# Shorter tail for the last batch: divide, high/low split and output projection done in halves across ScalarE, VectorE and TensorE, plus a shorter warm-up loop

A Trainium2 kernel in raw Bass, reviewed for correctness before it was run.

## The reference

~~~python
import numpy as np
import jax
import jax.numpy as jnp
def _softmax(x, axis=-1):
    return jax.nn.softmax(x, axis=axis)
def _gelu(x):
    return jax.nn.gelu(x, approximate=True)
def _silu(x):
    return jax.nn.silu(x)
def _sigmoid(x):
    return jax.nn.sigmoid(x)
def _layernorm(x, axis=-1, eps=1e-05):
    m = jnp.mean(x, axis=axis, keepdims=True)
    v = jnp.var(x, axis=axis, keepdims=True)
    return (x - m) / jnp.sqrt(v + eps)
def _scatter_add(tgt, idx, src, axis=0):
    return tgt.at[idx].add(src)
def _segment_sum(src, seg, n):
    return jax.ops.segment_sum(src, seg, n)
kernel_name = 'mk_adj_preln_d1_adj_r2_1a02b4'
def setup_inputs(seed: int=0):
    np.random.seed(seed)
    _w = jnp.asarray
    def _rec_inputs():
        import jax
        import jax.numpy as jnp
        _gk = jax.random.key(seed)
        x = -0.0002928 + 1 * jax.random.normal(jax.random.fold_in(_gk, 1), (16, 512, 256), jnp.float32)
        _a = jax.random.bernoulli(jax.random.fold_in(_gk, 2), 0.03125, (512, 512))
        _a = jnp.logical_or(_a, jnp.swapaxes(_a, -1, -2))
        _a = jnp.logical_or(_a, jnp.eye(512, dtype=bool))
        _af = _a.astype(jnp.float32)
        adj = _af
        return (x, adj)
    x, adj = _rec_inputs()
    def _L0_gnn_setup():
        import jax, jax.numpy as jnp
        import numpy as np
        B, N, D, H = (4, 1024, 256, 8)
        HD = D // H
        key = jax.random.key(seed)
        ks = jax.random.split(key, 10)
        x = jax.random.normal(ks[0], (B, N, D), dtype=jnp.float32)
        adj = (jax.random.uniform(ks[1], (N, N)) < 0.1).astype(jnp.float32)
        s = 1.0 / np.sqrt(D)
        Wq = jax.random.normal(ks[2], (D, D), dtype=jnp.float32) * s
        Wk = jax.random.normal(ks[3], (D, D), dtype=jnp.float32) * s
        Wv = jax.random.normal(ks[4], (D, D), dtype=jnp.float32) * s
        Wo = jax.random.normal(ks[5], (D, D), dtype=jnp.float32) * s
        bq = jnp.zeros((D,), jnp.float32)
        bk = jnp.zeros((D,), jnp.float32)
        bv = jnp.zeros((D,), jnp.float32)
        bo = jnp.zeros((D,), jnp.float32)
        return {'x': x, 'adj': adj, 'Wq': Wq, 'bq': bq, 'Wk': Wk, 'bk': bk, 'Wv': Wv, 'bv': bv, 'Wo': Wo, 'bo': bo}
    _L0_gnn_all = _L0_gnn_setup()
    _L0_gnn_in = {k: v for k, v in _L0_gnn_all.items() if k in ('Wq', 'bq', 'Wk', 'bk', 'Wv', 'bv', 'Wo', 'bo')}
    del _L0_gnn_all
    return {'x': x, 'adj': adj, 'L0_gnn_Wq': _L0_gnn_in['Wq'], 'L0_gnn_bq': _L0_gnn_in['bq'], 'L0_gnn_Wk': _L0_gnn_in['Wk'], 'L0_gnn_bk': _L0_gnn_in['bk'], 'L0_gnn_Wv': _L0_gnn_in['Wv'], 'L0_gnn_bv': _L0_gnn_in['bv'], 'L0_gnn_Wo': _L0_gnn_in['Wo'], 'L0_gnn_bo': _L0_gnn_in['bo']}
def reference(x, adj, L0_gnn_Wq, L0_gnn_bq, L0_gnn_Wk, L0_gnn_bk, L0_gnn_Wv, L0_gnn_bv, L0_gnn_Wo, L0_gnn_bo):
    import jax
    import jax.numpy as jnp
    def _L0_gnn_ref(x, adj, Wq, bq, Wk, bk, Wv, bv, Wo, bo):
        import jax, jax.numpy as jnp
        import numpy as np
        B, N, D, H = (4, 1024, 256, 8)
        HD = D // H
        b, n, d = x.shape
        q = (x @ Wq + bq).reshape(b, n, H, HD)
        k = (x @ Wk + bk).reshape(b, n, H, HD)
        v = (x @ Wv + bv).reshape(b, n, H, HD)
        scores = jnp.einsum('bqhd,bkhd->bhqk', q, k) / jnp.sqrt(jnp.float32(HD))
        scores = scores + (1.0 - adj)[None, None, :, :] * -1000000000.0
        attn = jax.nn.softmax(scores, axis=-1)
        out = jnp.einsum('bhqk,bkhd->bqhd', attn, v).reshape(b, n, d)
        return out @ Wo + bo
    h = jnp.maximum(_layernorm(x, axis=-1), 0.0)
    x = x + _L0_gnn_ref(h, adj, L0_gnn_Wq, L0_gnn_bq, L0_gnn_Wk, L0_gnn_bk, L0_gnn_Wv, L0_gnn_bv, L0_gnn_Wo, L0_gnn_bo)
    return x
_drawn_inputs = setup_inputs
def setup_inputs(seed=0):
    import zlib
    import numpy as np
    out = dict(_drawn_inputs(seed))
    spreads = {'L0_gnn_bq': (0.0, 0.8),
     'L0_gnn_bk': (0.0, 0.8),
     'L0_gnn_bv': (0.0, 0.1),
     'L0_gnn_bo': (0.0, 0.1)}
    factors = {}
    for name, (base, spread) in spreads.items():
        noise = np.random.default_rng([zlib.crc32(name.encode()), seed]).standard_normal(out[name].shape)
        drawn = base * np.exp(spread * noise) if base else spread * noise
        out[name] = jnp.asarray(drawn.astype(out[name].dtype))
    for name, factor in factors.items():
        out[name] = (out[name] * factor).astype(out[name].dtype)
    return out
~~~

## The kernel before

This version passed the check below.

~~~python
from contextlib import ExitStack
import concourse.bass as bass
from concourse import mybir
ALU = mybir.AluOpType
ACT = mybir.ActivationFunctionType
F32 = mybir.dt.float32
F32R = mybir.dt.float32r
P = 128
HEADS = 8
GROUP = 4
EPS = 1e-5
STACKED = 4 * 16
BIG = 1e9
HUGE = 3.0e38
SCORES_AHEAD = 3
MASK_AHEAD = 3
EXP_AHEAD = 2
SCORE_BANKS = 3
RING = 4
DVE_TURNED = 3
WARMING = 32
MISC = 2
MIX_AT = (1, 2, 3, 4)
RECIP_1, TURN_H, Q_0, K_0, OUT_0, OUT_1, RECIP_0, Q_1, K_1, V_0, V_1 = 0, (1, 2), 3, 4, 5, 6, 7, 8, 9, 10, 11
RECIP_AT = (20, 2)
TURN_H_AT = (4, 5)
Q_AT = ((8, 9, 10), (21, 22, 23))
K_AT = ((11, 12, 13), (24, 25, 26))
OUT_AT = ((14, 15, 16), (17, 18, 19))
V_AT = ((27, 28, 28), (29, 30, 30))
STATS_AT = (0, 0)
VARIANCE_AT = 0
NORMAL_AT = 3
INVERT_AT = (15, 31)
DIVIDE_AT = (22, 5)
ATTN_HI_AT = (24, 7)
def graph_attention(nc, x, adj, wq, bq, wk, bk, wv, bv, wo, bo, out):
    NB, N, D = x.shape
    HD = D // HEADS
    R = N // P
    C = D // P
    TILES = HEADS * R
    GRAINS = TILES // GROUP
    GT = GROUP * R
    SCALE = float(HD) ** -0.5
    assert HD == 32 and R == 4 and C == 2 and GROUP * HD == P and NB % 2 == 0
    x_rows = x.rearrange("b (p r) d -> b p r d", r=R)
    out_rows = out.rearrange("b (p r) d -> b p r d", r=R)
    with ExitStack() as ctx:
        def sb(name, shape, dt=F32):
            return ctx.enter_context(nc.sbuf_tensor(name, shape, dt))
        def psum(name, shape):
            return ctx.enter_context(nc.psum_tensor(name, shape, F32))
        def sem(name):
            return ctx.enter_context(nc.semaphore(name))
        ident = sb("ident", [P, P])
        minus_half = sb("minus_half", [P, R])
        mask = sb("mask", [P, R, N])
        w_q, w_k, w_v, w_o = (sb(n, [P, 2, C, D], F32R) for n in ("w_q", "w_k", "w_v", "w_o"))
        bias_q = sb("bias_q", [P, C])
        bias_qs = sb("bias_qs", [P, C])
        bias_k = sb("bias_k", [P, C])
        bias_v = sb("bias_v", [P, D])
        bias_o = sb("bias_o", [P, D])
        x_in = sb("x_in", [P, R, D])
        residual = sb("residual", [P, 2, R, D])
        bn = sb("bn", [P, R, 6])
        meanvar = sb("meanvar", [P, R, 2])
        variance = sb("variance", [P, R])
        rstd = sb("rstd", [P, R])
        h = sb("h", [P, R, D])
        hT = sb("hT", [P, 2, C, N], F32R)
        full = sb("full", [P, 2, N])
        split = sb("split", [P, C, 4, N], F32R)
        stack = sb("stack", [P, 2, HEADS, 2, N], F32R)
        v = sb("v", [P, 2, R, D])
        masked = sb("masked", [P, RING, N])
        negmax = sb("negmax", [P, TILES])
        probs = sb("probs", [P, RING, N])
        sums = sb("sums", [P, 2, TILES])
        probsT = sb("probsT", [P, 4, GROUP, R, P])
        adj_in = probsT[:, 3].rearrange("p j k q -> p (j k q)").rearrange("p (r n) -> p r n", r=R)
        w_in = probsT[:, 2, 0:2].rearrange("p j k q -> p (j k q)").rearrange("p (i c d) -> p i c d", i=2, c=C)
        recip = sb("recip", [P, GT])
        recip_wide = sb("recip_wide", [P, R, GROUP, HD])
        recipT = sb("recipT", [P, N])
        attn_full = sb("attn_full", [P, 2, N])
        attnT = sb("attnT", [P, 2, 2, N], F32R)
        ps_scores = psum("ps_scores", [P, SCORE_BANKS, N])
        ps_turned = psum("ps_turned", [P, 2, R, P])
        ps_mixed = psum("ps_mixed", [P, R, P])
        ps_misc = psum("ps_misc", [P, MISC, N])
        w_loaded = [sem(f"w_loaded{i}") for i in range(4)]
        bias_loaded = sem("bias_loaded")
        ident_made, bias_scaled, mask_made = sem("ident_made"), sem("bias_scaled"), sem("mask_made")
        x_loaded = sem("x_loaded")
        bn_made, meanvar_made = sem("bn_made"), sem("meanvar_made")
        variance_made, rstd_made = sem("variance_made"), sem("rstd_made")
        h_made, residual_made = sem("h_made"), sem("residual_made")
        hT_ready, hT_hi_made, hT_lo_made = sem("hT_ready"), sem("hT_hi_made"), sem("hT_lo_made")
        qk_ready, full_made, hi_made, split_made = sem("qk_ready"), sem("full_made"), sem("hi_made"), sem("split_made")
        stacked = [sem(f"stacked{head}") for head in range(HEADS)]
        v_ready, v_made = sem("v_ready"), sem("v_made")
        scores_ready, masked_made, probs_made = sem("scores_ready"), sem("masked_made"), sem("probs_made")
        turned, turned_out_act, turned_out_dve = sem("turned"), sem("turned_out_act"), sem("turned_out_dve")
        mixed = sem("mixed")
        recip_made, recip_spread, w_hi_made, w_split = sem("recip_made"), sem("recip_spread"), sem("w_hi_made"), sem("w_split")
        recipT_ready, recipT_made = sem("recipT_ready"), sem("recipT_made")
        divided, attn_hi_made, attn_lo_made = sem("divided"), sem("attn_hi_made"), sem("attn_lo_made")
        out_ready, y_made = sem("out_ready"), sem("y_made")
        y_stored = [sem(f"y_stored{i}") for i in range(2)]
        def bank(place):
            return ps_misc[:, place % MISC]
        def last_in_bank(w):
            return (TILES - 1 - w % SCORE_BANKS) // SCORE_BANKS * SCORE_BANKS + w % SCORE_BANKS
        def row_tiles(ap):
            return ap.rearrange("p (r d) -> p r d", r=2)
        block = ctx.enter_context(nc.Block())
        def slots(eng, slot):
            slot(0, 0, True, False)
            with eng.Fori(0, NB // 2 - 1) as i:
                slot(i * 2 + 1, 1, False, False)
                slot(i * 2 + 2, 0, False, False)
            slot(NB - 1, 1, False, True)
        @block.sync
        def _(sp):
            def load_x(b):
                sp.dma_start(x_in[:], x_rows[b]).then_inc(x_loaded, 16)
            def load_x_when_free(b):
                sp.wait_ge(residual_made, b)
                sp.nop(nofuse=True)
                sp.wait_ge(h_made, b)
                sp.nop(nofuse=True)
                load_x(b)
            def stack_half(b, par, c):
                sp.wait_ge(split_made, b * 4 + 2 * c + 2)
                sp.nop(nofuse=True)
                for j in range(GROUP):
                    for s, q_part, k_part in ((0, 0, 2), (1, 0, 3), (2, 1, 2), (3, 1, 3)):
                        src = split[HD * j:HD * j + HD, c, q_part:k_part + 1:k_part - q_part, :]
                        sp.dma_start(stack[HD * s:HD * s + HD, par, GROUP * c + j].bitcast(F32),
                                     src.bitcast(F32)).then_inc(stacked[GROUP * c + j], 16)
            def store(b, par, half):
                sp.wait_ge(y_made, b * 2 + half + 1)
                sp.nop(nofuse=True)
                sp.dma_start(out_rows[b][:, 2 * half:2 * half + 2, :],
                             residual[:, par, 2 * half:2 * half + 2, :]).then_inc(y_stored[half], 16)
            def slot(b, par, first, last, load=True):
                if not last:
                    if not first:
                        sp.wait_ge(scores_ready, b * TILES)
                        sp.nop(nofuse=True)
                    stack_half(b + 1, 1 - par, 0)
                if not first:
                    store(b - 1, 1 - par, 0)
                    store(b - 1, 1 - par, 1)
                if not last:
                    if load:
                        load_x_when_free(b + 2)
                    stack_half(b + 1, 1 - par, 1)
            load_x(0)
            sp.dma_start(w_in[:, 0], wq.rearrange("(c p) n -> p c n", p=P)).then_inc(w_loaded[0], 16)
            sp.dma_start(w_in[:, 1], wk.rearrange("(c p) n -> p c n", p=P)).then_inc(w_loaded[1], 16)
            for i, src in enumerate((wv, wo)):
                sp.wait_ge(w_split, i + 1)
                sp.dma_start(w_in[:, i], src.rearrange("(c p) n -> p c n", p=P)).then_inc(w_loaded[2 + i], 16)
            load_x_when_free(1)
            stack_half(0, 0, 0)
            stack_half(0, 0, 1)
            slot(0, 0, True, False)
            with sp.Fori(0, NB // 2 - 2) as i:
                slot(i * 2 + 1, 1, False, False)
                slot(i * 2 + 2, 0, False, False)
            slot(NB - 3, 1, False, False)
            slot(NB - 2, 0, False, False, load=False)
            slot(NB - 1, 1, False, True)
            store(NB - 1, 1, 0)
            store(NB - 1, 1, 1)
            sp.wait_ge(y_stored[0], 16 * NB)
            sp.wait_ge(y_stored[1], 16 * NB)
        @block.gpsimd
        def _(pool):
            def inverse_deviation(b):
                pool.wait_ge(meanvar_made, b * R + R)
                if not isinstance(b, int) or b > 0:
                    pool.wait_ge(h_made, b)
                pool.nop(nofuse=True)
                pool.tensor_scalar(variance[:], meanvar[:, :, 1], EPS, None, ALU.add).then_inc(variance_made, 1)
                pool.wait_ge(variance_made, b + 1)
                pool.tensor_tensor(rstd[:], variance[:], minus_half[:], ALU.pow).then_inc(rstd_made, 1)
            def add_residual(b, par, fresh):
                pool.wait_ge(x_loaded, b * 16 + 16)
                if not fresh:
                    pool.wait_ge(y_stored[0], b * 16 - 16)
                    pool.wait_ge(y_stored[1], b * 16 - 16)
                pool.tensor_tensor(residual[:, par], x_in[:], bias_o[:].unsqueeze(1).to_broadcast([P, R, D]),
                                   ALU.add).then_inc(residual_made, 1)
            def lo_part(b, c, i):
                pool.wait_ge(hi_made, b * 4 + 2 * c + i + 1)
                pool.tensor_tensor(split[:, c, 2 * i + 1], full[:, i], split[:, c, 2 * i].bitcast(F32),
                                   ALU.subtract).then_inc(split_made, 1)
            def attn_lo(b, g):
                pool.wait_ge(attn_hi_made, b * 2 + g + 1)
                if not isinstance(b, int) or b > 0:
                    pool.wait_ge(out_ready, b * 2)
                pool.tensor_tensor(attnT[:, 1, g], attn_full[:, g], attnT[:, 0, g].bitcast(F32),
                                   ALU.subtract).then_inc(attn_lo_made, 1)
            def slot(b, par, first, last):
                if not last:
                    inverse_deviation(b + 1)
                if not first:
                    attn_lo(b - 1, 1)
                if not last:
                    lo_part(b + 1, 0, 0)
                    lo_part(b + 1, 0, 1)
                    add_residual(b + 1, 1 - par, first)
                attn_lo(b, 0)
                if not last:
                    lo_part(b + 1, 1, 0)
                    lo_part(b + 1, 1, 1)
            pool.memset(ident[:], 0.0).then_inc(ident_made, 1)
            pool.memset(minus_half[:], -0.5).then_inc(ident_made, 1)
            pool.wait_ge(ident_made, 2)
            pool.affine_select(out=ident[:], in_=ident[:], compare_op=ALU.not_equal, fill=1.0, base=0,
                               pattern=[[-1, P]], channel_multiplier=1).then_inc(ident_made, 1)
            inverse_deviation(0)
            pool.wait_ge(bias_loaded, 80)
            pool.tensor_scalar(bias_qs[:], bias_q[:], SCALE, None, ALU.mult).then_inc(bias_scaled, 1)
            add_residual(0, 0, True)
            slots(pool, slot)
            attn_lo(NB - 1, 1)
        @block.scalar
        def _(act):
            def exponentials(b, par, u):
                t = b * TILES + u
                w = u % TILES
                act.wait_ge(masked_made, t + 1)
                if not isinstance(b, int) or t >= RING:
                    act.wait_ge(turned, t + 1 - RING)
                act.activation(probs[:, w % RING], masked[:, w % RING], ACT.Exp, scale=-1.0,
                               bias=negmax[:, w:w + 1],
                               accum_out=sums[:, par, w:w + 1]).then_inc(probs_made, 1)
            def take_turned(b, u, first):
                grain, j = u // GROUP, u % GROUP
                act.wait_ge(turned, b * TILES + u + 1)
                if not first or grain >= 4:
                    act.wait_ge(mixed, b * (GRAINS // 2) + grain // 2 - 1)
                act.copy(probsT[:, grain % 4, j], ps_turned[:, u % 2]).then_inc(turned_out_act, 1)
            def hT_hi(b, c):
                act.wait_ge(hT_ready, b * C + c + 1)
                act.activation(hT[:, 0, c], bank(TURN_H[c]), ACT.Relu).then_inc(hT_hi_made, 1)
            def take_qk(b, c, i, fresh):
                act.wait_ge(qk_ready, b * 4 + 2 * c + i + 1)
                if not fresh:
                    act.wait_ge(split_made, b * 4 + 2 * c + i - 1)
                if i == 0:
                    act.activation(full[:, 0], bank((Q_0, Q_1)[c]), ACT.Identity, scale=SCALE,
                                   bias=bias_qs[:, c:c + 1]).then_inc(full_made, 1)
                else:
                    act.activation(full[:, 1], bank((K_0, K_1)[c]), ACT.Identity,
                                   bias=bias_k[:, c:c + 1]).then_inc(full_made, 1)
            def take_recipT(b, g, fresh):
                act.wait_ge(recipT_ready, b * 2 + g + 1)
                if not fresh:
                    act.wait_ge(divided, b * 2 + g)
                act.copy(recipT[:], bank((RECIP_0, RECIP_1)[g])).then_inc(recipT_made, 1)
            def attn_hi(b, g):
                act.wait_ge(divided, b * 2 + g + 1)
                if not isinstance(b, int) or b > 0:
                    act.wait_ge(out_ready, b * 2)
                act.copy(attnT[:, 0, g], attn_full[:, g]).then_inc(attn_hi_made, 1)
            def slot(b, par, first, last):
                for u in range(TILES):
                    ahead = u + EXP_AHEAD
                    if not last or ahead < TILES:
                        exponentials(b, par ^ (ahead >= TILES), ahead)
                    if u % GROUP != DVE_TURNED:
                        take_turned(b, u, first)
                    if not first:
                        if u == RECIP_AT[1] + 1:
                            take_recipT(b - 1, 1, False)
                        if u == ATTN_HI_AT[1]:
                            attn_hi(b - 1, 1)
                    if u == RECIP_AT[0] + 1:
                        take_recipT(b, 0, first)
                    if u == ATTN_HI_AT[0]:
                        attn_hi(b, 0)
                    if not last:
                        for c in range(C):
                            if u == TURN_H_AT[c] + 1:
                                hT_hi(b + 1, c)
                            if u == Q_AT[c][-1] + 1:
                                take_qk(b + 1, c, 0, False)
                            if u == K_AT[c][-1] + 1:
                                take_qk(b + 1, c, 1, False)
            act.dma_start(bias_q[:], bq.rearrange("(c p) -> p c", p=P),
                          allow_slow_non_contiguous=True).then_inc(bias_loaded, 16)
            act.dma_start(bias_k[:], bk.rearrange("(c p) -> p c", p=P),
                          allow_slow_non_contiguous=True).then_inc(bias_loaded, 16)
            act.dma_start(bias_v[:], bv.unsqueeze(0).to_broadcast([P, D])).then_inc(bias_loaded, 16)
            act.dma_start(bias_o[:], bo.unsqueeze(0).to_broadcast([P, D])).then_inc(bias_loaded, 16)
            act.dma_start(adj_in[:], adj.rearrange("(p r) k -> p r k", r=R)).then_inc(bias_loaded, 16)
            hT_hi(0, 0)
            hT_hi(0, 1)
            act.wait_ge(bias_scaled, 1)
            act.wait_ge(bias_loaded, 80)
            for c in range(C):
                take_qk(0, c, 0, c == 0)
                take_qk(0, c, 1, c == 0)
            for u in range(EXP_AHEAD):
                exponentials(0, 0, u)
            slots(act, slot)
            take_recipT(NB - 1, 1, False)
            attn_hi(NB - 1, 1)
        @block.vector
        def _(dve):
            def statistics(b, rows):
                if rows[0] == 0:
                    dve.wait_ge(x_loaded, b * 16 + 16)
                for r in rows:
                    dve.bn_stats(bn[:, r], x_in[:, r]).then_inc(bn_made, 1)
            def mean_and_variance(b):
                dve.wait_ge(bn_made, b * R + R)
                if not isinstance(b, int) or b > 0:
                    dve.wait_ge(variance_made, b)
                dve.nop(nofuse=True)
                for r in range(R):
                    dve.bn_aggr(meanvar[:, r], bn[:, r]).then_inc(meanvar_made, 1)
            def normalise(b):
                dve.wait_ge(meanvar_made, b * R + R)
                dve.wait_ge(rstd_made, b + 1)
                if not isinstance(b, int) or b > 0:
                    dve.wait_ge(hT_ready, b * C)
                for r in range(R):
                    last = dve.tensor_scalar(h[:, r], x_in[:, r], meanvar[:, r, 0:1], rstd[:, r:r + 1],
                                             ALU.subtract, ALU.mult)
                last.then_inc(h_made, 1)
            def mask_tile(b, u):
                t = b * TILES + u
                w = u % TILES
                r = w // GROUP % R
                dve.wait_ge(scores_ready, t + 1)
                if not isinstance(b, int) or t >= RING:
                    dve.wait_ge(probs_made, t + 1 - RING)
                dve.nop(nofuse=True)
                dve.tensor_tensor_reduce(out=masked[:, w % RING], in0=ps_scores[:, w % SCORE_BANKS],
                                         in1=mask[:, r], scale=-1.0, scalar=HUGE, op0=ALU.add,
                                         op1=ALU.min, accum_out=negmax[:, w:w + 1]).then_inc(masked_made, 1)
            def take_turned(b, u, first):
                grain = u // GROUP
                dve.wait_ge(turned, b * TILES + u + 1)
                if not first or grain >= 4:
                    dve.wait_ge(mixed, b * (GRAINS // 2) + grain // 2 - 1)
                dve.tensor_copy(probsT[:, grain % 4, DVE_TURNED], ps_turned[:, u % 2]).then_inc(turned_out_dve, 1)
            def hT_lo(b, c):
                dve.wait_ge(hT_hi_made, b * C + c + 1)
                dve.scalar_tensor_tensor(hT[:, 1, c], bank(TURN_H[c]), 0.0, hT[:, 0, c].bitcast(F32),
                                         ALU.max, ALU.subtract).then_inc(hT_lo_made, 1)
            def hi_part(b, c, i):
                dve.wait_ge(full_made, b * 4 + 2 * c + i + 1)
                if not isinstance(b, int) or b > 0:
                    for j in range(GROUP):
                        dve.wait_ge(stacked[GROUP * c + j], b * STACKED)
                dve.tensor_copy(split[:, c, 2 * i], full[:, i]).then_inc(hi_made, 1)
            def take_v(b, par, half):
                dve.wait_ge(v_ready, b * 2 + half + 1)
                dve.tensor_tensor(v[:, par, 2 * half:2 * half + 2], row_tiles(bank((V_0, V_1)[half])),
                                  bias_v[:].unsqueeze(1).to_broadcast([P, 2, D]), ALU.add).then_inc(v_made, 1)
            def invert_sums(b, par, g, fresh):
                dve.wait_ge(probs_made, b * TILES + GT * (g + 1))
                dve.reciprocal(recip[:], sums[:, par, GT * g:GT * g + GT]).then_inc(recip_made, 1)
                dve.wait_ge(recip_made, b * 2 + g + 1)
                if not fresh:
                    dve.wait_ge(recipT_ready, b * 2 + g)
                dve.tensor_copy(recip_wide[:], recip[:].rearrange("p (r j) -> p r j", j=GROUP)
                                .unsqueeze(3).to_broadcast([P, R, GROUP, HD])).then_inc(recip_spread, 1)
            def divide(b, g):
                dve.wait_ge(mixed, b * (GRAINS // 2) + 2 * g + 2)
                dve.wait_ge(recipT_made, b * 2 + g + 1)
                if not isinstance(b, int) or b > 0:
                    dve.wait_ge(attn_lo_made, b * 2 + g - 1)
                dve.tensor_tensor(attn_full[:, g], ps_mixed[:].rearrange("p r q -> p (r q)"), recipT[:],
                                  ALU.mult).then_inc(divided, 1)
            def take_y(b, par, half):
                dve.wait_ge(out_ready, b * 2 + half + 1)
                dve.wait_ge(residual_made, b + 1)
                dve.tensor_tensor(residual[:, par, 2 * half:2 * half + 2], row_tiles(bank((OUT_0, OUT_1)[half])),
                                  residual[:, par, 2 * half:2 * half + 2], ALU.add).then_inc(y_made, 1)
            def slot(b, par, first, last):
                for u in range(TILES):
                    ahead = u + MASK_AHEAD
                    if not last or ahead < TILES:
                        mask_tile(b, ahead)
                    if u % GROUP == DVE_TURNED:
                        take_turned(b, u, first)
                    for g in range(2):
                        if u == INVERT_AT[g]:
                            invert_sums(b, par, g, first and g == 0)
                    if u == DIVIDE_AT[1] and not first:
                        divide(b - 1, 1)
                    if u == DIVIDE_AT[0]:
                        divide(b, 0)
                    for half in range(2):
                        if u == OUT_AT[half][-1] + 1 and not first:
                            take_y(b - 1, 1 - par, half)
                    if not last:
                        for half in range(2):
                            if u == STATS_AT[half]:
                                statistics(b + 1, (2 * half, 2 * half + 1))
                        if u == VARIANCE_AT:
                            mean_and_variance(b + 1)
                        if u == NORMAL_AT:
                            normalise(b + 1)
                        for c in range(C):
                            if u == TURN_H_AT[c] + 2:
                                hT_lo(b + 1, c)
                            if u == Q_AT[c][-1] + 2:
                                hi_part(b + 1, c, 0)
                            if u == K_AT[c][-1] + 2:
                                hi_part(b + 1, c, 1)
                        for half in range(2):
                            if u == V_AT[half][-1] + 1:
                                take_v(b + 1, 1 - par, half)
            def split_weights(n, w, i):
                dve.wait_ge(w_loaded[n], 16)
                dve.tensor_copy(w[:, 0], w_in[:, i]).then_inc(w_hi_made, 1)
                dve.wait_ge(w_hi_made, n + 1)
                dve.tensor_tensor(w[:, 1], w_in[:, i], w[:, 0].bitcast(F32), ALU.subtract).then_inc(w_split, 1)
            statistics(0, range(R))
            mean_and_variance(0)
            split_weights(0, w_q, 0)
            normalise(0)
            split_weights(1, w_k, 1)
            hT_lo(0, 0)
            hT_lo(0, 1)
            for c in range(C):
                for i in range(2):
                    hi_part(0, c, i)
                    dve.wait_ge(hi_made, 2 * c + i + 1)
                    dve.tensor_tensor(split[:, c, 2 * i + 1], full[:, i], split[:, c, 2 * i].bitcast(F32),
                                      ALU.subtract).then_inc(split_made, 1)
            split_weights(2, w_v, 0)
            dve.wait_ge(bias_loaded, 80)
            for r in range(R):
                last = dve.tensor_scalar(mask[:, r].rearrange("p (k q) -> p k q", k=R),
                                         adj_in[:, r].rearrange("p (q k) -> p k q", k=R),
                                         1.0, BIG, ALU.subtract, ALU.mult)
            last.then_inc(mask_made, 1)
            take_v(0, 0, 0)
            take_v(0, 0, 1)
            split_weights(3, w_o, 1)
            dve.wait_ge(mask_made, 1)
            for u in range(MASK_AHEAD):
                mask_tile(0, u)
            slots(dve, slot)
            divide(NB - 1, 1)
            take_y(NB - 1, 1, 0)
            take_y(NB - 1, 1, 1)
        @block.tensor
        def _(pe):
            PARTS = ((0, 0), (0, 1), (1, 0))
            def scores(b, par, u):
                t = b * TILES + u
                w = u % TILES
                g, r, j = w // GT, w // GROUP % R, w % GROUP
                if r == 0:
                    pe.wait_ge(stacked[GROUP * g + j], (b + u // TILES) * STACKED + STACKED)
                back = SCORE_BANKS if w >= SCORE_BANKS else w + TILES - last_in_bank(w)
                if not isinstance(b, int) or t >= back:
                    pe.wait_ge(masked_made, t + 1 - back)
                pe.matmul(ps_scores[:, w % SCORE_BANKS], stack[:, par, GROUP * g + j, 0, r * P:r * P + P],
                          stack[:, par, GROUP * g + j, 1], start=True, stop=True).then_inc(scores_ready, 1)
            def turn(b, u, first):
                t = b * TILES + u
                pe.wait_ge(probs_made, t + 1)
                if not first or u >= 2:
                    if (u - 2) % GROUP == DVE_TURNED:
                        pe.wait_ge(turned_out_dve, b * GRAINS + (u - 2) // GROUP + 1)
                    else:
                        done = (u - 2) // GROUP * 3 + (u - 2) % GROUP + ((u - 2) % GROUP < DVE_TURNED)
                        pe.wait_ge(turned_out_act, b * (TILES - GRAINS) + done)
                for k in range(R):
                    last = pe.transpose(ps_turned[:, u % 2, k], probs[:, u % RING, k * P:k * P + P], ident[:])
                last.then_inc(turned, 1)
            def mix(b, par, pair, k, first):
                g, half = pair // 2, pair % 2
                if k == 0:
                    pe.wait_ge(turned_out_act, b * (TILES - GRAINS) + 6 * pair + 6)
                    pe.wait_ge(turned_out_dve, b * GRAINS + 2 * pair + 2)
                    pe.wait_ge(v_made, b * 2 + 2)
                    if half == 0 and not (first and g == 0):
                        pe.wait_ge(divided, b * 2 + g)
                for j in range(GROUP):
                    head = GROUP * g + j
                    last = pe.matmul(ps_mixed[HD * j:HD * j + HD, 2 * half:2 * half + 2],
                                     v[:, par, k, head * HD:head * HD + HD],
                                     probsT[:, 2 * half:2 * half + 2, j, k], start=(k == 0), stop=(k == R - 1))
                if k == R - 1:
                    last.then_inc(mixed, 1)
            def turn_recip(b, g):
                pe.wait_ge(recip_spread, b * 2 + g + 1)
                place = bank((RECIP_0, RECIP_1)[g])
                for r in range(R):
                    last = pe.transpose(place[:, r * P:r * P + P],
                                        recip_wide[:, r].rearrange("p j d -> p (j d)"), ident[:])
                last.then_inc(recipT_ready, 1)
            def turn_h(b, c):
                pe.wait_ge(h_made, b + 1)
                for r in range(R):
                    last = pe.transpose(bank(TURN_H[c])[:, r * P:r * P + P], h[:, r, c * P:c * P + P], ident[:])
                last.then_inc(hT_ready, 1)
            def project_qk(b, place, w, half, part):
                h_part, w_part = PARTS[part]
                for c in range(C):
                    last = pe.matmul(bank(place), w[:, w_part, c, half * P:half * P + P], hT[:, h_part, c],
                                     start=(part == 0 and c == 0), stop=(part == 2 and c == C - 1))
                if part == 2:
                    last.then_inc(qk_ready, 1)
            def project_rows(left, w, place, half, third, done):
                for n in range(4 * third, 4 * third + 4):
                    i, part, c = n // 6, n // 2 % 3, n % 2
                    r = 2 * half + i
                    left_part, w_part = PARTS[part]
                    last = pe.matmul(bank(place)[:, i * D:i * D + D], left[:, left_part, c, r * P:r * P + P],
                                     w[:, w_part, c], start=(part == 0 and c == 0), stop=(part == 2 and c == C - 1))
                if third == 2:
                    last.then_inc(done, 1)
            def pieces_of_last(b, u, next_projected, final=False):
                if u == RECIP_AT[1]:
                    if final:
                        pe.wait_ge(y_made, b * 2)
                        pe.wait_ge(recipT_made, b * 2 + 1)
                    else:
                        pe.wait_ge(v_made, b * 2 + 3)
                    turn_recip(b, 1)
                for half in range(2):
                    for third in range(3):
                        if u == OUT_AT[half][third]:
                            if third == 0:
                                pe.wait_ge(attn_lo_made, b * 2 + 2)
                                pe.wait_ge(recipT_made, b * 2 + 2)
                                if next_projected:
                                    pe.wait_ge(full_made, b * 4 + 9 + half)
                                elif not final:
                                    pe.wait_ge(v_made, b * 2 + 4)
                            project_rows(attnT, w_o, (OUT_0, OUT_1)[half], half, third, out_ready)
            def pieces_of_next(b, u, first, loading):
                n = b * 4
                if u == TURN_H_AT[0]:
                    if not loading:
                        pe.wait_ge(v_made, b * 2)
                    turn_h(b, 0)
                if u == TURN_H_AT[1]:
                    if not loading:
                        if first:
                            pe.wait_ge(v_made, b * 2 - 1)
                        else:
                            pe.wait_ge(recipT_made, b * 2 - 2)
                    turn_h(b, 1)
                for half in range(2):
                    for part in range(3):
                        if u == Q_AT[half][part]:
                            if part == 0 and half == 0:
                                pe.wait_ge(hT_hi_made, b * C + C)
                                pe.wait_ge(hT_lo_made, b * C + 1)
                                if loading:
                                    pe.wait_ge(w_split, 1)
                            if part == 2 and half == 0:
                                pe.wait_ge(hT_lo_made, b * C + C)
                            if part == 0 and half == 1:
                                if loading:
                                    pe.wait_ge(full_made, n + 2)
                                elif first:
                                    pe.wait_ge(recipT_made, b * 2 - 1)
                                    pe.wait_ge(full_made, n + 2)
                                else:
                                    pe.wait_ge(y_made, b * 2 - 2)
                            project_qk(b, (Q_0, Q_1)[half], w_q, half, part)
                        if u == K_AT[half][part]:
                            if part == 0 and half == 0 and loading:
                                pe.wait_ge(w_split, 2)
                            if part == 0 and half == 1:
                                if loading:
                                    pe.wait_ge(full_made, n + 1)
                                else:
                                    pe.wait_ge(recipT_made, b * 2 - 1)
                            project_qk(b, (K_0, K_1)[half], w_k, half, part)
                for half in range(2):
                    for third in range(3):
                        if u == V_AT[half][third]:
                            if third == 0:
                                pe.wait_ge(full_made, n + 3 + half)
                                if loading:
                                    pe.wait_ge(w_split, 3)
                            project_rows(hT, w_v, (V_0, V_1)[half], half, third, v_ready)
            def slot(b, par, first, last):
                for u in range(TILES):
                    ahead = u + SCORES_AHEAD
                    if not last or ahead < TILES:
                        scores(b, par ^ (ahead >= TILES), ahead)
                    turn(b, u, first)
                    if u % 8 in MIX_AT:
                        pair, k = u // 8 - 1, MIX_AT.index(u % 8)
                        if pair >= 0:
                            mix(b, par, pair, k, first)
                        elif not first:
                            mix(b - 1, 1 - par, GRAINS // 2 - 1, k, False)
                    if not first:
                        pieces_of_last(b - 1, u, not last)
                    if u == RECIP_AT[0]:
                        if first:
                            pe.wait_ge(hT_lo_made, b * C + 2 * C)
                            pe.wait_ge(full_made, b * 4 + 4 + 2)
                        else:
                            pe.wait_ge(y_made, b * 2 - 1)
                        turn_recip(b, 0)
                    if not last:
                        pieces_of_next(b + 1, u, first, False)
            pe.wait_ge(ident_made, 3)
            with pe.Fori(0, WARMING) as _:
                pe.transpose(ps_scores[:, 0, :P], ident[:], ident[:])
            for u in range(TILES):
                pieces_of_next(0, u, True, True)
            for u in range(SCORES_AHEAD):
                scores(0, 0, u)
            pe.wait_ge(w_split, 4)
            slots(pe, slot)
            for k in range(R):
                mix(NB - 1, 1, GRAINS // 2 - 1, k, False)
            for u in range(TILES):
                pieces_of_last(NB - 1, u, False, final=True)
_INS = ["x", "adj", "L0_gnn_Wq", "L0_gnn_bq", "L0_gnn_Wk", "L0_gnn_bk", "L0_gnn_Wv", "L0_gnn_bv",
        "L0_gnn_Wo", "L0_gnn_bo"]
def kernel(**inputs):
    import concourse.bacc as bacc
    import numpy as np
    from concourse.bass_utils import run_bass_kernel_spmd
    nc = bacc.Bacc("TRN2", target_bir_lowering=False, num_devices=1)
    arrays, args = {}, []
    for name in _INS:
        a = np.ascontiguousarray(inputs[name])
        arrays[f"in_{name}_dram"] = a
        args.append(nc.dram_tensor(f"in_{name}_dram", a.shape, mybir.dt.from_np(a.dtype), kind="ExternalInput").ap())
    shape = inputs["x"].shape
    args.append(nc.dram_tensor("out_0_dram", shape, F32, kind="ExternalOutput").ap())
    graph_attention(nc, *args)
    r = run_bass_kernel_spmd(nc, [arrays], core_ids=[0])
    return r.results[0]["out_0_dram"]
~~~

## The change

After the last slot, nothing remains to hide the final batch's second head group, so the change tries to shorten that serial tail. The reciprocal transpose moves ahead of the last mix. The divide and the high/low split then run per half of the columns, with VectorE taking the low part over from GpSimd. The output projection does its first contraction half early and finishes each row half as soon as its operands land. The PE warm-up becomes 7 trips of 4 transposes.

~~~diff
--- before.py
+++ after.py
@@ -17,9 +17,9 @@
 EXP_AHEAD = 2
 SCORE_BANKS = 3
 RING = 4
 DVE_TURNED = 3
-WARMING = 32
+WARMING = 7
 MISC = 2
 MIX_AT = (1, 2, 3, 4)
 RECIP_1, TURN_H, Q_0, K_0, OUT_0, OUT_1, RECIP_0, Q_1, K_1, V_0, V_1 = 0, (1, 2), 3, 4, 5, 6, 7, 8, 9, 10, 11
 RECIP_AT = (20, 2)
@@ -227,9 +227,8 @@
             pool.wait_ge(bias_loaded, 80)
             pool.tensor_scalar(bias_qs[:], bias_q[:], SCALE, None, ALU.mult).then_inc(bias_scaled, 1)
             add_residual(0, 0, True)
             slots(pool, slot)
-            attn_lo(NB - 1, 1)
         @block.scalar
         def _(act):
             def exponentials(b, par, u):
                 t = b * TILES + u
@@ -310,9 +309,12 @@
             for u in range(EXP_AHEAD):
                 exponentials(0, 0, u)
             slots(act, slot)
             take_recipT(NB - 1, 1, False)
-            attn_hi(NB - 1, 1)
+            for half in range(2):
+                cols = slice(half * 2 * P, half * 2 * P + 2 * P)
+                act.wait_ge(divided, NB * 2 + half)
+                act.copy(attnT[:, 0, 1, cols], attn_full[:, 1, cols]).then_inc(attn_hi_made, 1)
         @block.vector
         def _(dve):
             def statistics(b, rows):
                 if rows[0] == 0:
@@ -452,9 +454,18 @@
             dve.wait_ge(mask_made, 1)
             for u in range(MASK_AHEAD):
                 mask_tile(0, u)
             slots(dve, slot)
-            divide(NB - 1, 1)
+            dve.wait_ge(recipT_made, NB * 2)
+            dve.wait_ge(out_ready, NB * 2 - 2)
+            for half in range(2):
+                cols = slice(half * 2 * P, half * 2 * P + 2 * P)
+                dve.wait_ge(mixed, NB * (GRAINS // 2) - 1 + half)
+                dve.tensor_tensor(attn_full[:, 1, cols], ps_mixed[:, 2 * half:2 * half + 2]
+                                  .rearrange("p r q -> p (r q)"), recipT[:, cols], ALU.mult).then_inc(divided, 1)
+                dve.wait_ge(attn_hi_made, NB * 2 + half)
+                dve.tensor_tensor(attnT[:, 1, 1, cols], attn_full[:, 1, cols], attnT[:, 0, 1, cols].bitcast(F32),
+                                  ALU.subtract).then_inc(attn_lo_made, 1)
             take_y(NB - 1, 1, 0)
             take_y(NB - 1, 1, 1)
         @block.tensor
         def _(pe):
@@ -524,15 +535,11 @@
                     last = pe.matmul(bank(place)[:, i * D:i * D + D], left[:, left_part, c, r * P:r * P + P],
                                      w[:, w_part, c], start=(part == 0 and c == 0), stop=(part == 2 and c == C - 1))
                 if third == 2:
                     last.then_inc(done, 1)
-            def pieces_of_last(b, u, next_projected, final=False):
+            def pieces_of_last(b, u, next_projected):
                 if u == RECIP_AT[1]:
-                    if final:
-                        pe.wait_ge(y_made, b * 2)
-                        pe.wait_ge(recipT_made, b * 2 + 1)
-                    else:
-                        pe.wait_ge(v_made, b * 2 + 3)
+                    pe.wait_ge(v_made, b * 2 + 3)
                     turn_recip(b, 1)
                 for half in range(2):
                     for third in range(3):
                         if u == OUT_AT[half][third]:
@@ -540,9 +547,9 @@
                                 pe.wait_ge(attn_lo_made, b * 2 + 2)
                                 pe.wait_ge(recipT_made, b * 2 + 2)
                                 if next_projected:
                                     pe.wait_ge(full_made, b * 4 + 9 + half)
-                                elif not final:
+                                else:
                                     pe.wait_ge(v_made, b * 2 + 4)
                             project_rows(attnT, w_o, (OUT_0, OUT_1)[half], half, third, out_ready)
             def pieces_of_next(b, u, first, loading):
                 n = b * 4
@@ -617,19 +624,34 @@
                     if not last:
                         pieces_of_next(b + 1, u, first, False)
             pe.wait_ge(ident_made, 3)
             with pe.Fori(0, WARMING) as _:
-                pe.transpose(ps_scores[:, 0, :P], ident[:], ident[:])
+                for _ in range(4):
+                    pe.transpose(ps_scores[:, 0, :P], ident[:], ident[:])
             for u in range(TILES):
                 pieces_of_next(0, u, True, True)
             for u in range(SCORES_AHEAD):
                 scores(0, 0, u)
             pe.wait_ge(w_split, 4)
             slots(pe, slot)
+            pe.wait_ge(y_made, NB * 2 - 2)
+            turn_recip(NB - 1, 1)
             for k in range(R):
                 mix(NB - 1, 1, GRAINS // 2 - 1, k, False)
-            for u in range(TILES):
-                pieces_of_last(NB - 1, u, False, final=True)
+            pe.wait_ge(attn_lo_made, NB * 2 - 1)
+            pe.wait_ge(recipT_made, NB * 2)
+            for c in range(C):
+                for half in range(2):
+                    if c == 1:
+                        pe.wait_ge(attn_lo_made, NB * 2 + half)
+                    for part, (left_part, w_part) in enumerate(PARTS):
+                        for i in range(2):
+                            r = 2 * half + i
+                            last = pe.matmul(bank((OUT_0, OUT_1)[half])[:, i * D:i * D + D],
+                                             attnT[:, left_part, c, r * P:r * P + P], w_o[:, w_part, c],
+                                             start=(c == 0 and part == 0), stop=(c == 1 and part == 2))
+                    if c == 1:
+                        last.then_inc(out_ready, 1)
 _INS = ["x", "adj", "L0_gnn_Wq", "L0_gnn_bq", "L0_gnn_Wk", "L0_gnn_bk", "L0_gnn_Wv", "L0_gnn_bv",
         "L0_gnn_Wo", "L0_gnn_bo"]
 def kernel(**inputs):
     import concourse.bacc as bacc
~~~

## The check

The check is the build for the chip, then a run in the instruction-level simulator with its race detector on. The run must end, and the outputs must be finite and agree with the reference within bounds. The ways it can end:

A. it passes
B. a data race: two accesses to the same memory (SBUF, PSUM or DRAM) that nothing orders, a PSUM bank conflict among them
C. a semaphore race: a wait that different increments can meet, or an increment or clear that is not ordered with a wait and can change what the wait sees
D. deadlock or hang: instructions wait on each other for ever, whether the build finds the cycle, the simulator stops, or the run times out
E. NaN or inf turns up in an output or on the way
F. wrong values: finite, but they differ from the reference by more than the check allows
G. a read of memory that was never written or still holds another tile's data, or an access out of bounds
H. the build refuses the kernel: no space, an operand or instruction that the hardware rules do not allow, or a check of the builder such as low-precision accumulation
I. the chip stops the program with an error

## The review, before the run

Numbers used: NB=16, TILES=32, GRAINS=8. Entering the tail, `divided`, `attn_hi_made`, `attn_lo_made`, `recipT_made` and `recipT_ready` are each due 31 increments from the slots. `out_ready` and `y_made` are due 30, and `mixed` is 63.

**Counts and liveness, safe.**
- VectorE raises `divided` to 32 and 33, and ScalarE waits for `NB * 2 + half`, which matches.
- `attn_hi_made` goes to 32 and 33 and is awaited the same way.
- `recipT_made` reaches 32 from the transpose that precedes the mix, so no cycle forms.
- `y_made` at 30 frees misc bank 0 for `turn_recip`. The dropped `recipT_made` wait concerned bank 1, and the wait for 32 before the projection covers it.

**Buffer reuse, safe.**
- `attn_full[:, 1]` and `attnT[:, :, 1]` are rewritten only after `dve.wait_ge(out_ready, NB * 2 - 2)`. The projection behind that count had itself waited for `attn_lo_made` 30. ScalarE inherits the order through `divided`.
- The VectorE read of its own `attn_full` is ordered through ScalarE's `attn_hi_made`.
- Columns match rows: half 0 is r = 0, 1.
- The warm-up is PE-only on one bank.

**PSUM bank of `ps_mixed`, the least trusted place.** The tensor is `[P, R, P]` fp32, 2 KiB per partition, exactly one bank. Pair 2 fills `[:, 0:2]` and pair 3 fills `[:, 2:4]`.
- The old `divide` waited for both pairs. The new half 0 waits for `mixed` at `NB * (GRAINS // 2) - 1` = 63, which is pair 2 only.
- Its other waits do not help. `recipT_made` 32 follows `turn_recip`, which PE issues before `mix(NB - 1, 1, GRAINS // 2 - 1, k, False)`. `out_ready` 30 is older still.
- So VectorE reads the first half of the bank while PE writes the other half on the same 128 partitions. Nothing orders the two.
- Timing makes the overlap real. After the last transpose, ScalarE needs one 512-column copy before VectorE starts, while PE has sixteen fp32 matmuls of 256 columns to run.
- The Trainium skill's PSUM page says such an access collides even at disjoint columns, because the conflict is per bank and quadrant.
- Elsewhere the kernel never lets two engines into one bank unordered. For example, pair 2 waits for `divided` before touching `ps_mixed`.

**Semaphore `attn_lo_made`, doubtful.** GpSimd makes increment 31 (`attn_lo(b, 0)` of the last batch) and VectorE now makes 32 and 33. VectorE's chain never waits for GpSimd's 31st. PE's `wait_ge(attn_lo_made, NB * 2 - 1)` could therefore be met by VectorE's half 0 if GpSimd is late. This arises later than the bank overlap.

**Accumulation bits in the output projection, wrong.** In the new nest `i` is innermost, and both column groups of one bank use `start=(c == 0 and part == 0)`.
- At c=0, part 0, i=0 starts columns 0–255. Then i=1 starts columns 256–511 and clears the written-bits of the whole bank.
- Part 1 for i=0 then finds clear bits and overwrites, losing the high×high product of heads 0–3.
- On the chip, rows r=0 and r=2 of the last batch would be finite and wrong. `project_rows` avoided this by finishing i=0 before i=1 (`i = n // 6`).
- It comes after the bank overlap.

`take_y` is safe: after `out_ready` 31 PE writes only the other bank. No uninitialised read, illegal operand or space problem was found.

The version cannot be right. The question is which check speaks first. The bank overlap comes earliest in the run, and the race detector covers bank conflicts. The shared semaphore comes next, then the accumulation bits.

A 2%, B 56%, C 15%, D 1%, E 1%, F 22%, G 1%, H 1%, I 1%

Forecast: B

## The result

The version failed with a data race.

~~~text
PsumBankConflict: PSUM bank conflict (core 0): DVE READ(ps_mixed) and the earlier PE WRITE(ps_mixed) both use PSUM bank 5, partitions 0-31, and nothing orders them: the earlier instruction is PE instruction #4993 and engine DVE is only synchronized with PE instructions through #4980. Two engines may not access one 2048-byte PSUM bank within the same 32-partition quadrant at the same time, reads included and whether or not their bytes overlap (here partitions 0-31 on PE and 0-127 on DVE): the bank is one single-ported RAM per partition and the hardware does not arbitrate. On trn2 the NEFF runs to completion and NRT reports TRAINIUM_NC_ERROR_TYPE_PSUM_COLLISION (NRT_EXEC_COMPLETED_WITH_ERR, code 1004), a colliding read can return corrupted data and a colliding Activation or DVE write is mostly dropped; measured for every pairing of a PE write, an Activation read or write and a DVE read or write in one block, clean across quadrants and across banks. Order the two with a semaphore wait, or put them on different banks. (neuron-cc's scheduler fences such pairs, in a pass concourse does not run; Tile serializes the accesses to each PSUM bank.)
Prior Instruction I-4855 :  PE Matmult out=[dt.float32@ps_mixed_set+256:[[512, 32], [1, 256]]] in=[dt.float32@probsT_set+4480:[[8192, 128], [2048, 2], [1, 128]], dt.float32@v_set+1920:[[2048, 128], [1, 32]]] start_tensor_calc=False stop_tensor_calc=True tile_size=(128, 32) tile_position=(0, 0) 
Current Instruction I-2698 : DVE TensorTensor wait:S[mixed]>=63 out=[dt.float32@attn_full_set+512:[[1024, 128], [1, 256]]] in=[dt.float32@ps_mixed_set:[[512, 128], [1, 256]], dt.float32@recipT_set:[[512, 128], [1, 256]]] op=AluOpType.mult  update:S[divided]++1
~~~

## Why

**Fault.** `ps_mixed` is `[P, R, P]` in fp32, which is 2048 bytes per partition, so both halves of a head group share one PSUM bank. `mix` writes pair 2 to `ps_mixed[..., 0:2]` and pair 3 to `ps_mixed[..., 2:4]`.

The old `divide` waited for `b * (GRAINS // 2) + 2 * g + 2`, which is 64 for the last batch and g = 1, so both pairs were finished. The new tail waits for `NB * (GRAINS // 2) - 1 + half`. For half 0 that is 63, the increment of pair 2 alone.

**Order of events.** After its slots, PE runs `turn_recip(NB - 1, 1)` and then the four `mix(NB - 1, 1, GRAINS // 2 - 1, k, False)` calls, sixteen matmuls into columns 256–511 of the bank. Only the last of them raises `mixed` to 64.

VectorE passes `recipT_made` 32, which follows `turn_recip`, then `out_ready` 30 and `mixed` 63. It then reads columns 0–255 on partitions 0–127. None of those waits covers a pair-3 matmul.

**The message matches.** The current instruction is a `DVE TensorTensor wait:S[mixed]>=63` that writes `attn_full_set+512`, the first half of group 1.

The prior instruction writes `ps_mixed_set+256` on 32 partitions. Its operand `probsT_set+4480` is 2·2048 + 3·128, meaning grain slot 2, j = 0, k = 3. Its `v_set+1920` is 1024 + 3·256 + 128, meaning par 1, k = 3, head 4. That is the thirteenth of pair 3's sixteen matmuls.

The gap from #4980 to #4993 is also thirteen. This fits VectorE being ordered only up to the instruction before pair 3's first matmul. It assumes that waits take no numbers, which nothing shown confirms.

**Repair.** No repair is shown. A small one is `dve.wait_ge(mixed, NB * (GRAINS // 2))` before the loop, in place of the per-half wait (not run). It would cure this conflict rather than hide it, because PE writes nothing to `ps_mixed` after that increment. The price is the overlap of the first divide with the last mix. Keeping that overlap would need pair 3 in another bank.

**Two further faults, by reading; the run stopped before it could show either.**
- In the new projection, i = 0 and i = 1 share a bank and both use `start=(c == 0 and part == 0)`. The second start clears the whole bank's written-bits. Part 1 of i = 0 then overwrites the first high×high product, which damages rows r = 0 and r = 2. Finishing i = 0 over all of `c` and `part` before i = 1 starts, as `project_rows` does, would keep the second start from clearing bits that i = 0 still needs (not run). Moving `i` outside `part` would not suffice while `c` stays outermost.
- GpSimd makes `attn_lo_made` 31 and VectorE makes 32 and 33 without waiting for it. PE's wait for `NB * 2 - 1` can be met by VectorE's first increment. `dve.wait_ge(attn_lo_made, NB * 2 - 1)` before the loop would order them (not run).

**No part in the conflict.** The warm-up change (7 trips of 4 transposes), the removed GpSimd `attn_lo`, ScalarE's halved copies and the simplified `pieces_of_last` do not touch `ps_mixed`.

**Not settled.** The evidence does not say how far the two accesses would overlap in time. It also does not say whether the version passes once all three places are repaired.

## On a chip

If the accesses overlap in time, yes: the Trainium skill's PSUM page says a TensorE write and a VectorE access in one bank and quadrant raise `PSUM_COLLISION` even at disjoint columns, the run ends with status 1004, and colliding reads mostly return wrong data. Whether they coincide on a given run is a matter of timing that nothing shown measures.

## The review in hindsight

The forecast was right, and the deciding step was sizing `ps_mixed` as "exactly one bank" and then counting the new wait: "63, which is pair 2 only". Checking that `recipT_made` and `out_ready` rest on PE work issued before the last mix closed the escape routes.

One sentence claimed too much. "Timing makes the overlap real" compared one copy with sixteen matmuls without durations. The message proves only that nothing orders the two. It names the thirteenth of those matmuls as the earlier instruction, so the simulator had taken PE at least that far into the mix; it is also the last of the sixteen to write partitions 0-31, so the message does not say whether the other three had run too. The verdict did not need the timing claim, since the absent wait is enough.

The 22% on wrong values and 15% on a semaphore race rested on two other faults the review had found, and it reasonably placed both after the bank overlap. The run neither confirms nor refutes them.

## What to carry to other kernels

When a wait on a whole PSUM result is split into waits on its parts, check whether the parts share a 2 KiB bank; if they do, reading one part while TensorE writes another in the same 32-partition quadrant is a conflict even at disjoint columns. Turn each new wait value into the exact instruction that reaches it, then list what the producing engine still writes into that bank afterwards. The Trainium skill's PSUM page adds a related check for reordered accumulations: a matmul that starts a group clears the written-bits of the whole bank in the quadrants it writes, so two column groups that are open together in one bank and quadrant cannot both start.
